# A change to a kernel

A Trainium2 kernel in Tile. Each change is traced through the code before it is run; then its result is given, and at the end why.

## The inputs

The reference program's inputs, by name, type and shape:

~~~text
L0_attn_hidden_states: float32 [16, 512, 256]
L0_attn_W_in: float32 [256, 1024]
L0_attn_conv_w: float32 [4, 512]
L0_attn_conv_b: float32 [512]
L0_attn_W_x: float32 [512, 48]
L0_attn_W_dt: float32 [16, 512]
L0_attn_b_dt: float32 [512]
L0_attn_A_log: float32 [512, 16]
L0_attn_D: float32 [512]
L0_attn_W_out: float32 [512, 256]
L0_ffn_w_gate: float32 [704, 256]
L0_ffn_w_up: float32 [704, 256]
L0_ffn_w_down: float32 [256, 704]
L1_attn_Wq: float32 [256, 256]
L1_attn_bq: float32 [256]
L1_attn_Wk: float32 [256, 256]
L1_attn_bk: float32 [256]
L1_attn_Wv: float32 [256, 256]
L1_attn_bv: float32 [256]
L1_attn_Wo: float32 [256, 256]
L1_attn_bo: float32 [256]
L1_ffn_base_w: float32 [256, 256]
L1_ffn_base_b: float32 [256]
L1_ffn_lora_A: float32 [256, 8]
L1_ffn_lora_B: float32 [8, 8, 256]
L1_ffn_router_w: float32 [8, 256]
L1_ffn_router_b: float32 [8]
~~~

## The kernel

This version passes the check below. Parts that the changes do not touch are left out, as marked.

~~~python
import itertools
from contextlib import ExitStack
import concourse.bass as bass
import concourse.tile as tile
from concourse import mybir
from concourse._compat import with_exitstack
from concourse.masks import make_identity
F32 = mybir.dt.float32
BF16 = mybir.dt.bfloat16
AF = mybir.ActivationFunctionType
ALU = mybir.AluOpType
AX = mybir.AxisListType
PSUM = bass.MemoryType.PSUM
P = 128
NB, SEQ, D = 16, 512, 256
NC4 = SEQ // P
KD = D // P
# ... lines 18 to 21 left out
NDC = DI // P
NS = 16
DTR = 16
DCONV = 4
NH, HD = 16, 16
NE, NR = 8, 8
NX = NE * NR + 1
# ... lines 29 to 62 left out
):
    nc = tc.nc
    const = ctx.enter_context(tc.tile_pool(name="const", bufs=1))
    ident = const.tile([P, P], F32, name="ident")
# ... lines 67 to 69 left out
    eps = const.tile([P, 1], F32, name="eps")
    nc.gpsimd.memset(eps, EPS)
    xs = []
# ... lines 73 to 82 left out
    def store_x(b):
        nc.sync.dma_start(out=out[b].rearrange("(c p) d -> p c d", p=P), in_=xs[b])
    def layernorm(b):
        x = xs[b]
        st = lnp.tile([P, NC4, 6], F32, name="st", tag="st")
        mv = lnp.tile([P, NC4, 2], F32, name="mv", tag="mv")
        for c in range(NC4):
            nc.vector.bn_stats(out=st[:, c, :], in_=x[:, c, :])
            nc.vector.bn_aggr(out=mv[:, c, :], in_=st[:, c, :])
        sd = lnp.tile([P, NC4], F32, name="sd", tag="sd")
        nc.scalar.activation(sd, mv[:, :, 1], AF.Sqrt, bias=eps)
        rs = lnp.tile([P, NC4], F32, name="rs", tag="rs")
        nc.vector.reciprocal(rs, sd)
        xh = lnp.tile([P, NC4, D], F32, name="xh", tag="xh")
        for c in range(NC4):
            nc.vector.tensor_scalar(
                xh[:, c, :], x[:, c, :], mv[:, c, 0:1], rs[:, c : c + 1],
                op0=ALU.subtract, op1=ALU.mult,
            )
        return xh
    def transpose_seq(xh, dst, psum_pool, tag, order=lambda ins: ins):
        for k in range(KD):
            pt = psum_pool.tile([P, SEQ], F32, name="pt", tag=tag)
            for c in range(NC4):
                order(nc.tensor.transpose(
# ... lines 108 to 113 stand in the diff
        s3 = src.rearrange("p (n k) -> p n k", k=BLK)
        d3 = dst.rearrange("p (n k) -> p n k", k=BLK)
        ns = pool.tile([P, nb], F32, name="ns", tag="q_ns")
        nc.vector.tensor_reduce(
            ns, s3, axis=AX.X, op=ALU.max, apply_absolute_value=True
        )
        nc.vector.tensor_scalar(ns, ns, -1.0 / 6.0, -1e-12, op0=ALU.mult, op1=ALU.min)
        ri = pool.tile([P, nb], F32, name="ri", tag="q_ri")
        nc.vector.reciprocal(ri, ns)
# ... lines 123 to 125 left out
        nc.vector.tensor_tensor(
            v3, s3, ri.unsqueeze(2).to_broadcast([P, nb, BLK]), op=ALU.mult
        )
        c = pool.tile([P, n], F32, name="c", tag="q_c")
        nc.scalar.activation(c, v, AF.Abs, scale=BIG)
        yield
        nc.vector.scalar_tensor_tensor(v, c, 1.5 * BIG, v, op0=ALU.max, op1=ALU.add)
        nc.vector.scalar_tensor_tensor(v, c, 1.5 * BIG, v, op0=ALU.max, op1=ALU.subtract)
        nc.vector.tensor_tensor(
            d3, v3, ns.unsqueeze(2).to_broadcast([P, nb, BLK]), op=ALU.mult
# ... lines 136 to 142 left out
    def ffn_phase(weights, src, dst, prepare=None, raws=(), keep=()):
        wgT, wuT, wdT = weights
        HF = DFF // 2
        with tc.tile_pool(name="f", bufs=2) as fp, tc.tile_pool(
            name="f_ps", bufs=2, space=PSUM
        ) as ps:
            xTs, hs, hqs = {}, {}, {}
# ... lines 150 to 173 left out
            def turn_up(q, dst):
                n = DFF // P
                for k in range(KD):
                    pt = ps.tile([P, 4, P], F32, name="pt", tag="tr")
# ... lines 178 to 184 left out
                pt = ps.tile([P, 4, P], F32, name="pt", tag="tr")
# ... lines 186 to 194 left out
            def turn_down(q, dst):
# ... lines 196 to 202 left out
                for f in range(KF):
                    pt = ps.tile([P, 4, P], F32, name="pt", tag="tr")
# ... lines 205 to 213 left out
            def make_x(b, xh=None):
                if xh is None:
                    xh = layernorm(b)
                xq = fp.tile([P, NC4, D], F32, name="xq", tag="xq")
                yield from quantise(
                    fp, xh.rearrange("p c d -> p (c d)"),
# ... lines 220 to 222 left out
                xT = fp.tile([P, KD, SEQ], F32, name="xT", tag="xT")
                transpose_seq(xq, xT, ps, "tr")
                xTs[b] = xT
            def make_h(b, pair, j):
                xT, h = xTs[b], hs[b, pair]
                c = pair * 2 + j
                for half in range(2):
                    h0 = j * DFF + half * HF
                    f0 = half * HF + (64 if j == 0 else 0)
                    g = ps.tile([P, HF], F32, name="g", tag="g")
                    u = ps.tile([P, HF], F32, name="u", tag="u")
                    for dst, w in ((g, wgT), (u, wuT)):
                        for k in range(KD):
                            nc.tensor.matmul(
                                dst, lhsT=xT[:, k, c * P : (c + 1) * P],
# ... lines 238 to 244 stand in the diff
                hq = fp.tile([P, 2 * DFF], F32, name="hq", tag="hq")
                hqs[b, pair] = hq
                yield from quantise(fp, h, hq, 2 * DFF)
            def make_o(b, pair, j):
                hq = hqs[b, pair]
                n = DFF // P
                f0 = j * (n + 1) * P
                hT = fp.tile([P, n, P], F32, name="hT", tag="hT")
                pt = ps.tile([P, 4, P], F32, name="pt", tag="tr")
                for f in range(4):
                    nc.tensor.transpose(
                        pt[:, f, :], hq[:, f0 + f * P : f0 + (f + 1) * P], ident
                    )
                nc.scalar.copy(hT[:, :4, :], pt)
                pt = ps.tile([P, 4, P], F32, name="pt", tag="tr")
                nc.tensor.transpose(pt[:, 0, :], hq[:, f0 + 4 * P : f0 + n * P], ident)
                if j == 0:
                    nc.tensor.transpose(pt[:, 1, :], hq[:, n * P : (n + 1) * P], ident)
                    rest = fp.tile([P, P], F32, name="rest", tag="rest")
                    nc.scalar.copy(rest, pt[:, 1, :])
                    open_o[b, pair] = [rest]
                nc.scalar.copy(hT[:, 4, :], pt[:, 0, :])
                o = ps.tile([P, D], F32, name="o", tag="o")
                for f in range(n):
                    last = nc.tensor.matmul(
# ... lines 270 to 281 left out
                for j, o in enumerate(os):
                    xc = xs[b][:, pair * 2 + j, :]
# ... lines 284 to 287 left out
            if raws:
# ... lines 289 to 296 left out
                first = make_x(0)
# ... lines 298 to 303 left out
            else:
                first = make_x(0, xs[0])
# ... lines 306 to 310 left out
            ahead = iter(())
            for n in range(len(units) + 2):
                H = units[n] if n < len(units) else None
                Q = units[n - 1] if 0 <= n - 1 < len(units) else None
                O = units[n - 2] if n >= 2 else None
                if H and H[1] == 0:
                    if H[0] + 3 < NB:
                        load_x(H[0] + 3, src and src[H[0] + 3])
                    ahead = make_x(H[0] + 1) if H[0] + 1 < NB else iter(())
# ... lines 320 to 343 left out
    def mamba_weights(mw):
# ... lines 345 to 393 left out
        with tc.tile_pool(name="mt", bufs=1) as mt:
            ct = mt.tile([P, NDC, DCONV], F32, name="ct")
# ... lines 396 to 404 left out
        for i in range(2):
            w["xp"].append(mw.tile([P, SEQ], F32, name=f"xp{i}"))
        w["xT"] = mw.tile([P, KD, SEQ], F32, name="xT")
        return w
    def mamba_phase(w, src, dst):
        with tc.tile_pool(name="m1", bufs=1) as m1, tc.tile_pool(
            name="m2", bufs=2
        ) as m2, tc.tile_pool(name="m_da", bufs=1, space=PSUM) as ps_da, tc.tile_pool(
            name="m_h", bufs=1, space=PSUM
        ) as ps_h, tc.tile_pool(name="m_y", bufs=1, space=PSUM) as ps_y, tc.tile_pool(
            name="m_ps", bufs=1, space=PSUM
        ) as ps, tc.tile_pool(name="m_d", bufs=2, space=bass.MemoryType.DRAM) as md:
# ... lines 417 to 443 left out
            spare = [y0, h0[:, 0, :], h0[:, 1, :]]
            turns = 0
            def mm():
# ... lines 447 to 450 left out
                return ps.tile([P, SEQ], F32, name="p", tag="mm")
# ... lines 452 to 470 left out
            def stats(b):
                st = m1.tile([P, NC4, 6], F32, name="st", tag="st", bufs=2)
                mv = m1.tile([P, NC4, 2], F32, name="mv", tag="mv", bufs=3)
# ... lines 474 to 482 left out
            def norm_scale(b):
                mv = norms[b]
                r, v, g, nm = (
# ... lines 486 to 503 left out
            def normalise(b, c0):
                r, nm = norms[b]
# ... lines 506 to 511 left out
            def prepare(b):
# ... lines 513 to 515 left out
                def turn(k):
                    p = mm()
                    for c in range(NC4):
                        tc.keep_in_program_order(nc.tensor.transpose(
                            p[:, c * P : (c + 1) * P], xh[:, c, k * P : (k + 1) * P], ident
                        ))
                    return p
# ... lines 523 to 539 left out
                def to_xp(c, p):
# ... lines 541 to 544 left out
                    xc = md.tile([4, 32, SEQ], F32, name="xc", tag="xc", bufs=4)
# ... lines 546 to 552 left out
                def to_u(c, p):
                    act(
                        us[c // 2][:, c % 2, :], p, AF.Identity,
                        bias=w["cb"][:, c : c + 1],
                    )
                xT = w["xT"]
                if b:
                    xh = xns.pop(b)
# ... lines 561 to 640 left out
                scale = norm_scale(b + 1)
# ... lines 642 to 702 left out
            def accumulate(b, c, k, g):
                if k == 0:
                    ys.append(ps_y.tile([P, SEQ], F32, name="y", tag="y"))
# ... lines 706 to 744 left out
            for t in range(STEPS * NB):
                b, c, k = where(t)
                s = t % STEPS
                if s == 0:
                    ahead = prepare(b + 1) if b + 1 < NB else close()
# ... lines 750 to 770 left out
                C = rows[b, k][:, :, 1, :]
# ... lines 772 to 785 left out
            finish_mult(*done.pop())
            for half in range(2):
                for _ in out_half(NB - 1, half):
                    pass
    def lora_weights(wpool):
        W = D + NE + NR
        wx = wpool.tile([P, KD, W], F32, name="lw_x")
        nc.sync.dma_start(
            out=wx[:, :, :D], in_=base_wT.rearrange("(k p) f -> p k f", p=P)
        )
        nc.sync.dma_start(
            out=wx[:, :, D : D + NE], in_=router_wT.rearrange("(k p) f -> p k f", p=P)
        )
        nc.sync.dma_start(
            out=wx[:, :, D + NE :], in_=lora_A.rearrange("(k p) f -> p k f", p=P)
        )
        nc.vector.tensor_scalar(wx[:, :, :D], wx[:, :, :D], 0.5, None, op0=ALU.mult)
        lb = wpool.tile([NX, D], F32, name="lw_B")
        nc.sync.dma_start(out=lb[: NE * NR, :], in_=lora_B.rearrange("e r d -> (e r) d"))
        nc.sync.dma_start(out=lb[NE * NR :, :], in_=base_b.unsqueeze(0))
        nc.vector.tensor_scalar(
            lb[NE * NR :, :], lb[NE * NR :, :], 0.5, None, op0=ALU.mult
        )
        br = wpool.tile([P, NE + NR], F32, name="lw_br")
# ... lines 810 to 940 stand in the diff
        HV = HD + 1
        VW = NH * HV + 16
        EOFF = (0, 512, 1024, 896)
        EW = 1280
        PEAK = (((3, 0),), ((2, 0),), ((1, 0), (0, 2 * P)))
        WEIGH = ((0,), (1,), (2, 3))
        wp, qs, ks, mxs, vas, qms, const, pools = {}, [], [], [], [], {}, {}, {}
        def constants(aw):
            for name, w in (("q", Wq), ("k", Wk), ("v", Wv), ("o", Wo)):
                t = aw.tile([P, KD, D], F32, name=f"w{name}")
                nc.sync.dma_start(out=t, in_=w.rearrange("(k p) f -> p k f", p=P))
                wp[name] = t
            bvb = aw.tile([P, D], F32, name="bvb")
            nc.sync.dma_start(out=bvb, in_=bv.unsqueeze(0).to_broadcast([P, D]))
            bob = aw.tile([P, D], F32, name="bob")
            nc.sync.dma_start(out=bob, in_=bo.unsqueeze(0).to_broadcast([P, D]))
            yield
            bq_t = aw.tile([P, KD], F32, name="bq_t")
            nc.sync.dma_start(out=bq_t, in_=bq.rearrange("(k p) -> p k", p=P))
            nc.vector.tensor_scalar(bq_t, bq_t, 0.25, None, op0=ALU.mult)
            bk_t = aw.tile([P, KD], F32, name="bk_t")
            nc.sync.dma_start(out=bk_t, in_=bk.rearrange("(k p) -> p k", p=P))
            prow = aw.tile([P, 1], F32, name="prow")
            nc.gpsimd.iota(
                prow, pattern=[[0, 1]], base=0, channel_multiplier=1,
# ... lines 966 to 989 left out
            for i in range(2):
                for j in range(NJ):
# ... lines 992 to 997 left out
                    nc.vector.tensor_scalar(
                        k, pos, slope[:, j : j + 1], neg_m, op0=ALU.mult, op1=ALU.add
                    )
                    ks.append(k)
                    yield
            id16 = aw.tile([P, P], BF16, name="id16")
            nc.vector.tensor_copy(id16, ident)
            mask = aw.tile([P, 2 * P], BF16, name="mask")
            nc.vector.memset(mask, 0.0)
            for i in range(2):
                square = mask[:, i * P : (i + 1) * P]
                nc.gpsimd.affine_select(
                    out=square, in_=square, compare_op=ALU.is_ge,
                    fill=MASKED, base=0, pattern=[[-1, P]], channel_multiplier=1,
                )
            mask_k = aw.tile([P, 2, P], BF16, name="mask_k")
            nc.vector.memset(mask_k, 0.0)
            for i in range(2):
                nc.gpsimd.affine_select(
                    out=mask_k[:, i, :], in_=mask_k[:, i, :], compare_op=ALU.is_ge,
                    fill=MASKED, base=0, pattern=[[1, P]], channel_multiplier=-1,
                )
            yield
            for r in range(3):
                if r < 2:
                    mx = aw.tile([P, NC4, 4, 32], F32, name=f"mx{r}")
# ... lines 1024 to 1031 stand in the diff
            )
        def at(b, j):
            return (b % 2) * NJ + j
        def matmul(out, **kw):
            tc.keep_in_program_order(nc.tensor.matmul(out, **kw))
        def transpose(out, in_):
            tc.keep_in_program_order(nc.tensor.transpose(out, in_, ident))
        def project(b):
            x = xs[b]
            ap, ps = pools["sbuf"], pools["psum"]
            st = ap.tile([P, NC4, 6], F32, name="st", tag="st")
            mv = ap.tile([P, NC4, 2], F32, name="mv", tag="mv")
            for c in range(NC4):
                nc.vector.bn_stats(out=st[:, c, :], in_=x[:, c, :])
                nc.vector.bn_aggr(out=mv[:, c, :], in_=st[:, c, :])
            v = ap.tile([P, NC4], F32, name="v", tag="v")
            g = ap.tile([P, NC4], F32, name="g", tag="g")
            rs = ap.tile([P, NC4], F32, name="rs", tag="rs")
            nc.vector.tensor_scalar(v, mv[:, :, 1], EPS, None, op0=ALU.add)
            with tc.issue_after(const["exp"].ins):
                nc.scalar.activation(rs, v, AF.Ln)
            nc.scalar.activation(rs, rs, AF.Exp, scale=-0.5)
            for _ in range(2):
                nc.vector.tensor_tensor(g, rs, v, op=ALU.mult)
                nc.vector.scalar_tensor_tensor(
                    g, g, -0.5, rs, op0=ALU.mult, op1=ALU.mult
                )
                nc.vector.scalar_tensor_tensor(
                    rs, g, 1.5, rs, op0=ALU.add, op1=ALU.mult
                )
            xh = ap.tile([P, NC4, D], F32, name="xh", tag="xh", bufs=1)
            for c in range(NC4):
                nc.vector.tensor_scalar(
                    xh[:, c, :], x[:, c, :], mv[:, c, 0:1], rs[:, c : c + 1],
                    op0=ALU.subtract, op1=ALU.mult,
                )
            yield 0, False
            xT = ap.tile([P, KD, SEQ], F32, name="xT", tag="xT", bufs=1)
            for k in range(KD):
                p = ps.tile([P, SEQ], F32, name="p", tag="mm")
                for c in range(NC4):
                    transpose(
                        p[:, c * P : (c + 1) * P], xh[:, c, k * P : (k + 1) * P]
# ... lines 1075 to 1095 stand in the diff
                            rhs=xT[:, k, :], start=(k == 0), stop=(k == KD - 1),
# ... lines 1097 to 1105 stand in the diff
                        )
                    else:
                        nc.vector.tensor_scalar(
                            r, p, bk_t[:, m : m + 1], None, op0=ALU.add
                        )
                    for h in range(8):
                        i, j = h % 4, 2 * m + h // 4
                        nc.sync.dma_start(
                            out=ring[at(b, j)][32 * i : 32 * i + HD, :],
                            in_=r[HD * h : HD * (h + 1), :],
# ... lines 1116 to 1122 stand in the diff
                        matmul(
                            p[:, c, :], lhsT=xT[:, k, t * P : (t + 1) * P],
                            rhs=wp["v"][:, k, :], start=(k == 0), stop=(k == KD - 1),
# ... lines 1126 to 1134 stand in the diff
                    p.rearrange("p c (h e) -> p c h e", e=HD),
                    bvb.rearrange("p (h e) -> p h e", e=HD).unsqueeze(1).to_broadcast(
                        [P, 2, NH, HD]
                    ),
                    op=ALU.add,
                )
                xc = x[:, 2 * half : 2 * half + 2, :]
                with tc.issue_after(values.ins):
                    nc.vector.tensor_tensor(
                        xc, xc, bob.unsqueeze(1).to_broadcast([P, 2, D]), op=ALU.add
                    )
                yield 3, False
        def peak_score(b, j, part, pair, s):
            q, k = qs[at(b, j)], ks[at(b, j)]
# ... lines 1149 to 1160 left out
        def peak_max(b, j, part, pair, s):
            mx = mxs[(b * NJ + j) % 2]
# ... lines 1163 to 1173 left out
        def peak_rows(b, j):
            mx = mxs[(b * NJ + j) % 2]
            ap, ps = pools["sbuf"], pools["psum"]
# ... lines 1177 to 1214 left out
        def apply(b, j, eT, o):
            va = vas[b % 3]
# ... lines 1217 to 1225 left out
        def divide(j, o, os):
            ap, ps = pools["sbuf"], pools["psum"]
# ... lines 1228 to 1244 left out
        def close(b, os):
            ap, ps = pools["sbuf"], pools["psum"]
            oT = ap.tile([P, KD, SEQ], F32, name="oTk", tag="oTk", bufs=1)
            for k in range(KD):
                p = ps.tile([P, SEQ], F32, name="p", tag="mm")
# ... lines 1250 to 1253 left out
                nc.scalar.copy(oT[:, k, :], p)
                yield 2, False
            for half in range(2):
                r = ps.tile([P, 2, D], F32, name="r", tag="mm")
                for c in range(2):
                    t = 2 * half + c
                    for k in range(KD):
                        matmul(
                            r[:, c, :], lhsT=oT[:, k, t * P : (t + 1) * P],
                            rhs=wp["o"][:, k, :], start=(k == 0), stop=(k == KD - 1),
                        )
                    if c == 0:
                        yield 3, True
                xc = xs[b][:, 2 * half : 2 * half + 2, :]
# ... lines 1268 to 1286 stand in the diff
                half = [False, False]
                def aside(cost, last):
                    nonlocal owed
                    owed += cost
                    source, empty = 0, 0
                    while owed > 0 or (last and any(half)):
                        if any(half):
                            source = half.index(True)
                        if source == 0:
                            got = next(side[0], None) if side else None
                            if got is None and side:
                                side.pop(0)
                                continue
                        else:
                            got = next(ahead, None)
                        if got is None:
                            empty += 1
                            if empty == 2:
                                owed = 0
                                break
                        else:
                            empty = 0
                            owed -= got[0]
                            half[source] = got[1]
# ... lines 1311 to 1322 stand in the diff
                    for n in (NC4 * NX, NC4 * (NE + NR), NC4 * NE, NC4):
                        got.append(four[3][:, o : o + n])
                        o += n
                    return got
                def mix_norm(b):
                    x = xs[b]
                    st = ap.tile([P, NC4, 6], F32, name="st", tag="st")
                    mv = ap.tile([P, NC4, 2], F32, name="mv", tag="mv")
                    for c in range(NC4):
                        nc.vector.bn_stats(out=st[:, c, :], in_=x[:, c, :])
                        nc.vector.bn_aggr(out=mv[:, c, :], in_=st[:, c, :])
                    v = ap.tile([P, NC4], F32, name="v", tag="v")
                    g = ap.tile([P, NC4], F32, name="g", tag="g")
                    rs = ap.tile([P, NC4], F32, name="rs", tag="rs")
                    nc.vector.tensor_scalar(v, mv[:, :, 1], EPS, None, op0=ALU.add)
                    with tc.issue_after(const["exp"].ins):
                        nc.scalar.activation(rs, v, AF.Ln)
                    nc.scalar.activation(rs, rs, AF.Exp, scale=-0.5)
                    for _ in range(2):
                        nc.gpsimd.tensor_tensor(g, rs, v, op=ALU.mult)
                        nc.gpsimd.tensor_tensor(g, g, rs, op=ALU.mult)
                        nc.gpsimd.tensor_scalar(
# ... lines 1345 to 1351 stand in the diff
                        xh = ap.tile([P, NC4, D], F32, name="xh", tag="xh", bufs=1)
                    else:
                        xh = ap.tile([P, KD, SEQ], F32, name="xT", tag="xT", bufs=1)
                        xh = xh.rearrange("p k s -> p (k s)").rearrange(
# ... lines 1356 to 1362 stand in the diff
                            )
                            continue
                        nc.scalar.activation(
                            xh[:, c, :], x[:, c, :], AF.Identity,
                            bias=g[:, c : c + 1], scale=rs[:, c : c + 1],
                        )
                    xhs[b] = xh
                def mix_turn(b):
                    xT = parts(b)[:KD]
                    for k in range(KD):
                        p = ps.tile([P, SEQ], F32, name="p", tag="mm")
                        for c in range(NC4):
                            transpose(
                                p[:, c * P : (c + 1) * P],
                                xhs[b][:, c, k * P : (k + 1) * P],
                            )
                        nc.scalar.copy(xT[k], p)
                        yield 2, False
                def mix_base(b):
                    W = D + NE + NR
                    *xT, _, cb, s, ex, mx = parts(b)
                    cb = cb.rearrange("p (c n) -> p c n", c=NC4)
                    s = s.rearrange("p (c n) -> p c n", c=NC4)
                    ex = ex.rearrange("p (c n) -> p c n", c=NC4)
# ... lines 1387 to 1393 stand in the diff
                        else:
                            o = ps_s.tile([P, 2, SEQ], F32, name="s", tag="sp", bufs=2)
                        for j in range(m):
                            c = c0 + j
                            for k in range(KD):
                                matmul(
                                    o[:, j, :W], lhsT=xT[k][:, c * P : (c + 1) * P],
                                    rhs=wx[:, k, :], start=(k == 0), stop=(k == KD - 1),
# ... lines 1402 to 1404 left out
                        nc.vector.tensor_tensor(
                            s[:, c0 : c0 + m, :], o[:, :, D:W],
                            br.unsqueeze(1).to_broadcast([P, m, NE + NR]), op=ALU.add,
                        )
                        xc = xs[b][:, c0 : c0 + m, :]
                        nc.vector.tensor_tensor(xc, xc, o[:, :, :D], op=ALU.add)
                        if c0 < NC4 - m:
                            yield 3, False
                    lg, mid = s[:, :, :NE], s[:, :, NE:]
                    nc.vector.tensor_reduce(mx, lg, axis=AX.X, op=ALU.max)
                    nc.vector.tensor_tensor(
                        ex, lg, mx.unsqueeze(2).to_broadcast([P, NC4, NE]),
                        op=ALU.subtract,
# ... lines 1418 to 1421 left out
                    gt = ap.tile([P, NC4, NE], BF16, name="gt", tag="gt", bufs=1)
                    nc.vector.tensor_tensor(
                        gt, ex, mx.unsqueeze(2).to_broadcast([P, NC4, NE]), op=ALU.mult
                    )
                    nc.vector.tensor_tensor(
                        cb[:, :, : NE * NR].rearrange("p c (e r) -> p c e r", e=NE),
                        gt.unsqueeze(3).to_broadcast([P, NC4, NE, NR]),
                        mid.unsqueeze(2).to_broadcast([P, NC4, NE, NR]), op=ALU.mult,
                    )
                    yield 3, False
                def mix_experts(b):
                    *_, cT, cb, s, ex, mx = parts(b)
                    cb = cb.rearrange("p (c n) -> p c n", c=NC4)
                    p = ps.tile([P, SEQ], F32, name="p", tag="mm")
                    for c in range(NC4):
                        transpose(p[:NX, c * P : (c + 1) * P], cb[:, c, :])
                    nc.scalar.copy(cT[:NX, :], p[:NX, :])
                    yield 2, False
                    for half_ in range(2):
                        o = ps.tile([P, 2, D], F32, name="r", tag="mm")
                        for j in range(2):
                            c = 2 * half_ + j
                            matmul(
                                o[:, j, :], lhsT=cT[:NX, c * P : (c + 1) * P], rhs=lb,
                                start=True, stop=True,
# ... lines 1447 to 1453 stand in the diff
                    for b in range(2):
                        yield from mix_turn(b)
                        mix_norm(b + 2)
                    for b in range(2):
# ... lines 1458 to 1477 stand in the diff
                    C = units[u - 1] if 0 <= u - 1 < len(units) else None
                    Dn = units[u - 2] if u >= 2 else None
# ... lines 1480 to 1486 stand in the diff
                        mix_norm(0)
                        mix_norm(1)
                    for n, (part, pair) in enumerate(steps):
                        W = C if n else Dn
                        wpart, wpair = steps[n - 1]
                        turns = []
                        if A:
                            sp = ps_s.tile([P, 2, SEQ], F32, name="s", tag="sp", bufs=2)
                            turns.append(peak_score(*A, part, pair, sp))
                        if W:
                            sw = ps_s.tile([P, 2, SEQ], F32, name="s", tag="sw")
                            turns.append(weigh_score(*W, wpart, wpair, sw))
                        while turns:
                            turns = [t for t in turns if next(t, turns) is not turns]
                        if W:
                            weigh_exp(*W, wpart, wpair, sw, eTs[W])
                        if A:
                            peak_max(*A, part, pair, sp)
                        if n == 0:
                            if C:
                                peak_rows(*C)
                                eTs[C] = ap.tile([P, 4, EW], F32, name="eT", tag="eT")
                            if Dn:
                                if Dn[1] == 0:
                                    oss[Dn[0]] = ap.tile([P, NC4, D], F32, name="os", tag="os")
                                o = ps.tile([P, SEQ], F32, name="o", tag="mm")
                                apply(*Dn, eTs.pop(Dn), o)
                                side.append(divide(Dn[1], o, oss[Dn[0]]))
                                next(side[-1])
# ... lines 1516 to 1523 stand in the diff
                        elif n:
                            owed += over / 4
                        if n:
                            aside((4 if n == 1 else 3) if A else 5, n == 5)
                while side:
                    aside(4, True)
                for _ in ahead:
                    pass
    fd = ctx.enter_context(
        tc.tile_pool(name="fd", bufs=1, space=bass.MemoryType.DRAM)
    )
    xd, xe = (
        [fd.tile([P, NC4, D], F32, name=f"{n}{b}") for b in range(NB)] for n in ("xd", "xe")
    )
    with tc.tile_pool(name="mw", bufs=1) as mw:
        with tc.tile_pool(name="x", bufs=1) as xp, tc.tile_pool(
            name="fw", bufs=1
        ) as fw, tc.tile_pool(name="ln", bufs=2) as lnp:
            hold_x(xp)
            weights = ffn_weights(fw)
            kept = [
                fd.tile([P, t.shape[1], t.shape[2]], F32, name=f"wd{i}")
                for i, t in enumerate(weights)
# ... lines 1547 to 1553 left out
    xp = ctx.enter_context(tc.tile_pool(name="x2", bufs=1))
# ... lines 1555 to 1557 left out
    with tc.tile_pool(name="fw2", bufs=1) as fw, tc.tile_pool(
        name="ln2", bufs=2
    ) as lnp:
        weights = []
# ... lines 1562 to 1566 left out
    lw = ctx.enter_context(tc.tile_pool(name="lw", bufs=1))
    weights = lora_weights(lw)
# ... lines 1569 to 1600 left out
def kernel(**inputs):
# ... lines 1602 to 1608 left out
    for name in _INS:
# ... lines 1610 to 1612 left out
        args.append(
            nc.dram_tensor(
# ... lines 1615 to 1617 left out
    for i, (shape, dtype) in enumerate(_OUTS):
        dt = _mybir.dt.from_np(_np.dtype(dtype))
        args.append(nc.dram_tensor(f"out_{i}_dram", shape, dt, kind="ExternalOutput").ap())
# ... lines 1621 to 1625 left out
~~~

## The check

Each version is built for the chip and then run in the instruction-level simulator with its race detector on. The run must end, and the outputs must be finite and agree with the reference within bounds. A version can fail by a data race, a semaphore race, a deadlock, NaN or inf, wrong values, a read of memory that it has not written, or a refusal by the build. The simulator fills memory that was never written with NaN and refuses most reads of bytes that still belong to an earlier tile. Tile gives a tile its slot at its first write; tiles of one tag take their slots in the order in which the code first writes them, while other ready work may be reordered; a deadlock over slots is found when the kernel is built. The race detector takes semaphore waits and drains, with what follows from them, as order. Queue order serves between TensorE's matmuls and transposes, except in the row-tile case below; on another engine it does not order a compute instruction's write after an earlier compute instruction's read, whatever the distance. It also counts as data races, when nothing orders them, two engines on one PSUM bank and 32-partition quadrant, reads included; two matmuls from different row tiles of one tiling mode into one bank and quadrant; and two Pool instructions in which different Q7 cores both read or both write the same 16 partitions, the cores being counted from each operand's start partition. A wait on an engine's compute instruction covers its earlier compute instructions. Most reads of SBUF or PSUM bytes last written under another tensor's name are refused, padding included.

## Change 1, to the kernel above

~~~diff
--- before.py
+++ after.py
@@ -108,6 +108,7 @@
                     pt[:, c * P : (c + 1) * P], xh[:, c, k * P : (k + 1) * P], ident
                 ))
             nc.scalar.copy(dst[:, k, :], pt)
+    silu = []
     BIG = float(2 ** 22)
     def quantise(pool, src, dst, n):
         nb = n // BLK
@@ -238,7 +239,7 @@
                                 rhs=w[:, k, f0 : f0 + HF], start=(k == 0), stop=(k == KD - 1),
                             )
                     sl = fp.tile([P, HF], F32, name="sl", tag="sl", bufs=3)
-                    nc.scalar.activation(sl, g, AF.Silu)
+                    silu.append(nc.scalar.activation(sl, g, AF.Silu))
                     nc.vector.tensor_tensor(h[:, h0 : h0 + HF], sl, u, op=ALU.mult)
             def quantise_h(b, pair):
                 h = hs.pop((b, pair))
@@ -810,131 +811,6 @@
         nc.vector.memset(br, 0.0)
         nc.sync.dma_start(out=br[:, :NE], in_=router_b.unsqueeze(0).to_broadcast([P, NE]))
         return wx, lb, br
-    def lora_phase(weights, last, beside=None, heads=None):
-        wx, lb, br = weights
-        W = D + NE + NR
-        with tc.tile_pool(name="l", bufs=2) as lp, tc.tile_pool(
-            name="l_b", bufs=2, space=PSUM
-        ) as ps_b, tc.tile_pool(name="l_ps", bufs=2, space=PSUM) as ps:
-            xhs, xTs, copies = {}, {}, []
-            cbs = []
-            for i in range(3):
-                cb = lp.tile([P, NC4, NX], F32, name=f"cb{i}", tag=f"cb{i}", bufs=1)
-                nc.gpsimd.memset(cb[:, :, NE * NR :], 1.0)
-                cbs.append(cb)
-            def norm(b):
-                x = xs[b]
-                st = lp.tile([P, NC4, 6], F32, name="st", tag="st")
-                mv = lp.tile([P, NC4, 2], F32, name="mv", tag="mv")
-                for c in range(NC4):
-                    nc.vector.bn_stats(out=st[:, c, :], in_=x[:, c, :])
-                    nc.vector.bn_aggr(out=mv[:, c, :], in_=st[:, c, :])
-                sd = lp.tile([P, NC4], F32, name="sd", tag="sd")
-                nc.scalar.activation(sd, mv[:, :, 1], AF.Sqrt, bias=eps)
-                rs = lp.tile([P, NC4], F32, name="rs", tag="rs")
-                nc.vector.reciprocal(rs, sd)
-                nm = lp.tile([P, NC4], F32, name="nm", tag="nm")
-                nc.vector.scalar_tensor_tensor(
-                    nm, mv[:, :, 0], -1.0, rs, op0=ALU.mult, op1=ALU.mult
-                )
-                xh = lp.tile([P, NC4, D], F32, name="xh", tag="xh")
-                for c in range(NC4):
-                    nc.scalar.activation(
-                        xh[:, c, :], x[:, c, :], AF.Identity,
-                        bias=nm[:, c : c + 1], scale=rs[:, c : c + 1],
-                    )
-                xhs[b] = xh
-            def turn(b):
-                xT = lp.tile([P, KD, SEQ], F32, name="xT", tag="xT")
-                transpose_seq(xhs.pop(b), xT, ps, "tr")
-                xTs[b] = xT
-            def base(b):
-                xT = xTs.pop(b)
-                s = lp.tile([P, NC4, NE + NR], F32, name="s", tag="s")
-                for half in range(2):
-                    o = ps_b.tile([P, 2, SEQ], F32, name="ob", tag="ob")
-                    for j in range(2):
-                        c = 2 * half + j
-                        for k in range(KD):
-                            nc.tensor.matmul(
-                                o[:, j, :W], lhsT=xT[:, k, c * P : (c + 1) * P],
-                                rhs=wx[:, k, :], start=(k == 0), stop=(k == KD - 1),
-                            )
-                    nc.vector.tensor_tensor(
-                        s[:, 2 * half : 2 * half + 2, :], o[:, :, D:W],
-                        br.unsqueeze(1).to_broadcast([P, 2, NE + NR]), op=ALU.add,
-                    )
-                    xc = xs[b][:, 2 * half : 2 * half + 2, :]
-                    nc.vector.tensor_tensor(xc, xc, o[:, :, :D], op=ALU.add)
-                lg, mid = s[:, :, :NE], s[:, :, NE:]
-                mx = lp.tile([P, NC4], F32, name="mx", tag="mx")
-                nc.vector.tensor_reduce(mx, lg, axis=AX.X, op=ALU.max)
-                ex = lp.tile([P, NC4, NE], F32, name="ex", tag="ex")
-                nc.vector.tensor_tensor(
-                    ex, lg, mx.unsqueeze(2).to_broadcast([P, NC4, NE]), op=ALU.subtract
-                )
-                nc.scalar.activation(ex, ex, AF.Exp)
-                nc.vector.tensor_reduce(mx, ex, axis=AX.X, op=ALU.add)
-                nc.vector.reciprocal(mx, mx)
-                gt = lp.tile([P, NC4, NE], BF16, name="gt", tag="gt")
-                nc.vector.tensor_tensor(
-                    gt, ex, mx.unsqueeze(2).to_broadcast([P, NC4, NE]), op=ALU.mult
-                )
-                cb = cbs[b % 3]
-                nc.vector.tensor_tensor(
-                    cb[:, :, : NE * NR].rearrange("p c (e r) -> p c e r", e=NE),
-                    gt.unsqueeze(3).to_broadcast([P, NC4, NE, NR]),
-                    mid.unsqueeze(2).to_broadcast([P, NC4, NE, NR]), op=ALU.mult,
-                )
-            def experts(b):
-                cb = cbs[b % 3]
-                pt = ps.tile([P, SEQ], F32, name="ct", tag="tr")
-                for c in range(NC4):
-                    nc.tensor.transpose(
-                        pt[:NX, c * P : (c + 1) * P], cb[:, c, :], ident
-                    )
-                cT = lp.tile([NX, SEQ], F32, name="cT", tag="cT")
-                copies.append(nc.scalar.copy(cT, pt[:NX, :]))
-                for half in range(2):
-                    o = ps.tile([P, 2, D], F32, name="o", tag="o")
-                    for j in range(2):
-                        c = 2 * half + j
-                        nc.tensor.matmul(
-                            o[:, j, :], lhsT=cT[:, c * P : (c + 1) * P], rhs=lb,
-                            start=True, stop=True,
-                        )
-                    xc = xs[b][:, 2 * half : 2 * half + 2, :]
-                    nc.vector.tensor_tensor(xc, xc, o, op=ALU.add)
-                if last:
-                    store_x(b)
-            for b in range(NB + 3):
-                if 0 <= b - 3:
-                    experts(b - 3)
-                if 0 <= b - 2 < NB:
-                    base(b - 2)
-                if 0 <= b - 1 < NB:
-                    turn(b - 1)
-                if b < NB:
-                    norm(b)
-                if heads is not None:
-                    if 0 < b < NB:
-                        next(beside, None)
-                        if b % 2:
-                            next(beside, None)
-                    if b == NB - 1:
-                        for _ in beside:
-                            pass
-                    if b == NB:
-                        norm(0)
-                    if b == NB + 1:
-                        turn(0)
-                        first = heads(0, xTs.pop(0), None, ps, "tr", nc.tensor.matmul)
-                        for _ in range(4):
-                            next(first)
-                    if b == NB + 2:
-                        for _ in first:
-                            pass
-        return copies[-1]
     def attn_phase(weights):
         RS, RM = HD, HD + 1
         NJ = NH // 4
@@ -1024,8 +900,7 @@
                     nc.gpsimd.memset(mx, 0.0)
                     mxs.append(mx)
                 va = aw.tile([P, NC4, VW], F32, name=f"va{r}")
-                if r == 0:
-                    nc.gpsimd.memset(va, 1.0)
+                nc.gpsimd.memset(va, 1.0)
                 vas.append(va)
             const.update(
                 bvb=bvb, bob=bob, bq_t=bq_t, bk_t=bk_t, id16=id16, mask=mask, mask_k=mask_k
@@ -1075,21 +950,10 @@
                     )
                 nc.scalar.copy(xT[:, k, :], p)
                 yield 2, False
-            yield from heads(b, xT, ap, ps, "mm", matmul)
-        def heads(b, xT, ap, ps, tag, matmul):
-            x = xs[b]
-            spare = iter(())
-            if ap is None:
-                spare = iter(
-                    [
-                        va.rearrange("p c w -> p (c w)")[:, i * SEQ : (i + 1) * SEQ]
-                        for va in vas[1:] for i in range(2)
-                    ]
-                )
             bvb, bob, bq_t, bk_t = (const[n] for n in ("bvb", "bob", "bq_t", "bk_t"))
             for m in range(KD):
                 for name, ring in (("q", qs), ("k", ks)):
-                    p = ps.tile([P, SEQ], F32, name="p", tag=tag)
+                    p = ps.tile([P, SEQ], F32, name="p", tag="mm")
                     for k in range(KD):
                         matmul(
                             p, lhsT=wp[name][:, k, m * P : (m + 1) * P],
@@ -1097,9 +961,7 @@
                         )
                         if k == 0:
                             yield 3, True
-                    r = next(spare, None)
-                    if r is None:
-                        r = ap.tile([P, SEQ], F32, name=f"{name}u", tag=f"{name}u")
+                    r = ap.tile([P, SEQ], F32, name=f"{name}u", tag=f"{name}u")
                     if name == "q":
                         nc.scalar.activation(
                             r, p, AF.Identity, bias=bq_t[:, m : m + 1], scale=0.25
@@ -1116,7 +978,7 @@
                         )
                     yield 3, False
             for half in range(2):
-                p = ps.tile([P, 2, D], F32, name="p", tag=tag)
+                p = ps.tile([P, 2, D], F32, name="p", tag="mm")
                 for c in range(2):
                     t = 2 * half + c
                     for k in range(KD):
@@ -1126,9 +988,6 @@
                         )
                     if c == 0:
                         yield 3, True
-                if ap is None and half == 0:
-                    for va in vas[1:]:
-                        nc.gpsimd.memset(va, 1.0)
                 dst = vas[b % 3][:, 2 * half : 2 * half + 2, : NH * HV]
                 values = nc.vector.tensor_tensor(
                     dst.rearrange("p c (h e) -> p c h e", e=HV)[:, :, :, :HD],
@@ -1268,19 +1127,17 @@
                 nc.vector.tensor_tensor(xc, xc, r, op=ALU.add)
                 yield 3, False
         with tc.tile_pool(name="aw", bufs=1) as aw:
-            behind = lora_phase(weights, False, constants(aw), heads)
             with tc.tile_pool(name="a", bufs=2) as ap, tc.tile_pool(
                 name="a_s", bufs=1, space=PSUM
             ) as ps_s, tc.tile_pool(name="a_ps", bufs=2, space=PSUM) as ps:
                 pools.update(sbuf=ap, psum=ps)
-                with tc.issue_after(behind.ins):
+                with tc.issue_after(silu[-1].ins):
                     const["exp"] = nc.scalar.preload_act_table_set("natural_log_exp_and_others")
                 units = [(b, j) for b in range(NB) for j in range(NJ)]
-                coming = {}
+                coming, none_left = {}, iter(())
                 def begin(b):
                     coming[b] = project(b)
                     next(coming[b])
-                begin(1)
                 ahead = iter(())
                 eTs, oss, side = {}, {}, []
                 owed = 0
@@ -1311,12 +1168,12 @@
                         source = 1 - source
                 wx, lb, br = weights
                 rows_of, xhs, started = [], {}, set()
-                free = [t for j in range(NJ) for t in (qs[at(NB - 2, j)], ks[at(NB - 2, j)])]
+                free = []
                 def parts(b):
-                    if b % 4 < 2:
+                    if free and b % 4 < 2:
                         four = free[4 * (b % 2) : 4 * (b % 2) + 4]
                     else:
-                        e = rows_of[0].rearrange("p i w -> p (i w)")
+                        e = rows_of[b % 4 // 2].rearrange("p i w -> p (i w)")
                         o = 2048 * (b % 2)
                         four = [e[:, o + SEQ * i : o + SEQ * (i + 1)] for i in range(4)]
                     o, got = 0, four[:3]
@@ -1345,7 +1202,7 @@
                             g, g, -0.5, 1.5, op0=ALU.mult, op1=ALU.add
                         )
                         nc.gpsimd.tensor_tensor(rs, rs, g, op=ALU.mult)
-                    if b >= 4:
+                    if b >= 4 or not free:
                         nc.gpsimd.tensor_tensor(g, mv[:, :, 0], rs, op=ALU.mult)
                         nc.gpsimd.tensor_scalar(g, g, -1.0, None, op0=ALU.mult)
                     if b % 2 == 0:
@@ -1356,7 +1213,7 @@
                             "p (c d) -> p c d", c=NC4
                         )
                     for c in range(NC4):
-                        if b < 4:
+                        if b < 4 and free:
                             nc.vector.tensor_scalar(
                                 xh[:, c, :], x[:, c, :], mv[:, c, 0:1],
                                 rs[:, c : c + 1], op0=ALU.subtract, op1=ALU.mult,
@@ -1387,7 +1244,7 @@
                     if b % 4 not in started:
                         started.add(b % 4)
                         nc.gpsimd.memset(cb[:, :, NE * NR :], 1.0)
-                    m = 1 if b < 2 else 2
+                    m = 1 if b < 2 and free else 2
                     for c0 in range(0, NC4, m):
                         if m == 1:
                             o = ps.tile([P, 1, SEQ], F32, name="p", tag="mm")
@@ -1447,7 +1304,7 @@
                             )
                         xc = xs[b][:, 2 * half_ : 2 * half_ + 2, :]
                         nc.vector.tensor_tensor(xc, xc, o, op=ALU.add)
-                        if half_ == 1:
+                        if half_ == 1 and free:
                             store_x(b)
                         yield 3, False
                 def mix_first():
@@ -1458,20 +1315,36 @@
                         yield from mix_base(b)
                     for b in range(2):
                         yield from mix_experts(b)
-                def mix_rest():
-                    for n in range(3, NB + 4):
+                def mix_rounds(first):
+                    for n in range(first + 1, NB + 4):
                         none = iter(())
                         turn = mix_turn(n - 1) if n - 1 < NB else none
-                        base = mix_base(n - 2) if 2 <= n - 2 < NB else none
-                        expert = mix_experts(n - 4) if 2 <= n - 4 else none
-                        if 4 <= n < NB:
+                        base = mix_base(n - 2) if first <= n - 2 < NB else none
+                        expert = mix_experts(n - 4) if first <= n - 4 else none
+                        if first + 2 <= n < NB:
                             mix_norm(n)
+                        if not free:
+                            if n < NB:
+                                next(making, None)
+                            if n == NB:
+                                begin(0)
                         for of in (
                             turn, base, base, expert, turn, base, expert, base, expert
                         ):
                             got = next(of, None)
                             if got is not None:
                                 yield got
+                making = constants(aw)
+                for _ in range(2):
+                    rows_of.append(ap.tile([P, 4, EW], F32, name="eT", tag="eT"))
+                mix_norm(0)
+                mix_norm(1)
+                for _ in mix_rounds(0):
+                    next(coming.get(0, none_left), None)
+                for _ in coming.pop(0):
+                    pass
+                started.clear()
+                begin(1)
                 steps = [(part, pair) for part in range(3) for pair in range(2)]
                 for u in range(len(units) + 2):
                     A = units[u] if u < len(units) else None
@@ -1480,7 +1353,11 @@
                     if A and A[1] == 0:
                         for _ in ahead:
                             pass
-                        ahead = coming.pop(A[0] + 1, None) or mix_first()
+                        ahead = coming.pop(A[0] + 1, None)
+                        if ahead is None:
+                            for j in range(NJ):
+                                free.extend((qs[at(NB - 2, j)], ks[at(NB - 2, j)]))
+                            ahead = mix_first()
                     if A and A[1] == 2 and A[0] + 2 < NB:
                         begin(A[0] + 2)
                     if A == (NB - 1, 0):
@@ -1516,8 +1393,8 @@
                                 if Dn[1] == NJ - 1:
                                     side.append(close(Dn[0], oss.pop(Dn[0])))
                         if u == len(units) and n == 0:
-                            rows_of.append(ap.tile([P, 4, EW], F32, name="eT", tag="eT"))
-                            ahead = itertools.chain(ahead, mix_rest())
+                            rows_of[1] = ap.tile([P, 4, EW], F32, name="eT", tag="eT")
+                            ahead = itertools.chain(ahead, mix_rounds(2))
                         if n == 1:
                             over = min(owed, 0)
                             owed -= over
~~~

### Trace

1. The diff, hunk by hunk.
 - `silu = []` is added, and each Silu activation is appended.
 - `lora_phase` is removed, with its pools `l`, `l_b`, `l_ps` and its `behind` return.
 - All three `va` tiles get `memset(va, 1.0)` in `constants`.
 - `heads` is folded into `project`: tag "mm", and `r` comes from `ap` tags `qu`/`ku`. The `spare` views of `vas[1:]` and the late memset go.
 - `issue_after(silu[-1].ins)` now guards the table preload.
 - `free` starts empty. `parts` picks `rows_of[b % 4 // 2]` when `free` is empty. `mix_norm`, `mix_base` and `mix_experts` branch on `free`.
 - `mix_rest` becomes `mix_rounds(first)`, used with 0 and 2. Two `eT` tiles are allocated up front, `started` is cleared, and `free` is filled at the last batch.
 - `rows_of.append` becomes `rows_of[1] = `.

2. Generator scheduling in `mix_rounds(0)`: n runs 1..19. At n=1, turn is mix_turn(0), base needs 0 <= -1 and is none, expert is none, and `first + 2 <= n` fails, so norms 0 and 1 come from the two direct calls. At n=2, turn(1), base(0), norm(2). At n=3, turn(2), base(1), norm(3). At n=4, turn(3), base(2), expert(0), norm(4). At n=19, turn none, base none (17 is not < 16), expert(15). Batch coverage is 0..15 for all four stages.

3. Are the generators exhausted? mix_turn yields twice and is asked twice. mix_base with m=2 yields at c0=0 and then once at the end, 2 yields, and is asked 4 times. If the omitted matmul lines yield per block (the `3, True` pattern), that makes 4. mix_experts yields once after the copy and once per half, 3, and is asked 3 times. The store line and all additions precede the last yield. Nothing needed lies after it.

4. Do the slots of `parts` collide? With `free` empty, b%4 = 0,1 use rows_of[0] at offsets 0 and 2048; b%4 = 2,3 use rows_of[1]. Each eT is 4*1280 = 5120 floats, and 2048+2048 = 4096 fits. four[3] holds 4*65 + 64 + 32 + 4 = 360 of 512. Batch b's expert runs at n=b+4 while turn(b+3) runs in that round, and turn(b+4) runs at n=b+5. Slot reuse is after expert(b). That closes by tile dependencies and order.

5. Norm buffers: xh for even b uses tag `xh` bufs=1, odd uses tag `xT` bufs=1. Norm(n) is called at the start of round n and turn(n-1) follows. Norm(n) writes the slot last held by b=n-2, whose turn ran at n-1. So the slot is released. `xhs[b]` for n-1 is the other tag. Closed.

6. `begin(0)` at n=16: `project(0)` advances to its first yield, after allocating xh (tag xh) and writing it. Norms end at n=15 (odd, tag xT). Tag xh was last norm(14), turned at n=15. At n=16 turn(15) reads tag xT through xhs[15]. project(0)'s second step allocates tag `xT` and writes copies there. The outer loop calls `next(coming.get(0, none_left))` after each item yielded. In round 16 the order is turn, base, base, expert, turn. After the first turn yield, project(0) allocates its xT tile and its first write, `nc.scalar.copy(xT[:,0,:], p)`, is emitted before mix_turn(15) k=1, which reads the old tile of tag xT with bufs=1. Is this so?

7. Follow it. Round 16, `begin(0)` executes inside the generator when it resumes, and project(0) reaches `yield 0, False`. Then `got = next(turn)`: mix_turn(15) k=0 runs its four transposes reading `xhs[15]`, the tile of tag `xT` since 15 % 2 = 1, then copies and yields. The consumer then calls next on coming[0]: the `xT = ap.tile(... tag="xT", bufs=1)` line, four transposes, the copy into xT k=0. That copy is the first write of the new xT tile, and its slot is held by mix tile 15 until its release, which depends on all accessors. mix_turn(15) k=1, four reads, is emitted only at the fifth position of the round.

8. Could the scheduler run the later reads first? The reads of k=1 are `transpose`, wrapped in `tc.keep_in_program_order`. The project's own transposes (k=0) precede them in TensorE order and do not need the xT slot; they need only a PSUM "mm" slot. Copy k=0 waits for the slot. The mix k=1 transposes come behind: base(14) matmuls and expert(12) lie between on TensorE, each taking a tag "mm" or "sp" PSUM slot, tag "mm" bufs=2.

9. Count tag "mm" (pool bufs=2) in code order after project copy k=0. project's p (slot held until its copy). Next in the round: base (sp tag), consumer: project k=1 p, tag mm, whose copy also writes xT and waits. Now both mm slots are held by project p tiles, whose copies wait for mix tile 15. After the second base, project's q matmul reads xT and takes another mm tile. Mix_turn(15) k=1 wants an mm tile after those; tiles of one tag are first written in code order, so it cannot get one before the copies. The copies wait for the xT slot, which waits for mix_turn(15) k=1. That is a cycle, if the yields fall as printed.

10. Check whether that count survives the left-out lines. Even with one project tile outstanding, the first q matmul reads xT through `keep_in_program_order` and sits ahead of mix_turn k=1 on TensorE. Project steps taken before turn k=1: after turn (k=0), after base, after base, after expert (if it yields). These are step 1 = copy k=0, step 2 = copy k=1, step 3 = q matmul k=0. The ordering alone closes a loop. Is xh assumption right: could odd batches use tag xh? The diff shows `if b % 2 == 0:` xh else `xT`.

11. Does the outer consumer really see `coming[0]` then? `coming.get(0, none_left)` is evaluated in the loop body after each yielded item, and begin(0) ran before round 16's first yield. n == NB is 16, `not free` is true. And turn at n=16 is mix_turn(15), as `n - 1 < NB` is 15 < 16. mix_turn's k=1 reads `xhs[b]`, the same tile. xh.rearrange is a view of it, with the tag xT slot.

12. Other places. `making` is advanced at n=1..15, 15 times; its yields are partly left out, so whether `constants` finishes cannot be counted fully: two printed yields plus 2*NJ = 8 in the ks loop plus one before `va`, 11, and more may be hidden. The `va` memsets precede `const.update`. mix_norm's `const["exp"]` is set before. `started.clear()` makes the ones column be rewritten after eTs reuse, which is right, and `rows_of[1]` is re-bound before use by b%4 = 2,3. The `silu` list holds instructions of the second FFN phase, earlier in program order.

13. Weighing. The slot loop in round 16 depends only on printed lines: tag `xT`, bufs=1, new tile's first write between two reads of the old one, with TensorE order pinned. It is found when the kernel is built, so it precedes any run. The chief doubt is that the interleaving is read from yields printed in part. The forecast is that the build meets a slot deadlock on `xT` between `project(0)` and `mix_turn(15)`.

Verdict before the run: it deadlocks (chance of passing: 7 in 100).

### Result

The version deadlocked.

~~~text
DeadlockException: Deadlock detected!
Tile xT_17833 (needed by I-17839, InstTensorCopy from kernel.py::951) is waiting for a slot of tag 'xT' (without tag= or offset=, a tile's tag is its name) of pool 'a' (bufs=1); all of that tag's slots are held by xT_17747.
Tile mv_19356 (needed by I-19358, InstBNStatsAggregate from kernel.py::921) is waiting for a slot of tag 'mv' (without tag= or offset=, a tile's tag is its name) of pool 'a' (bufs=2); all of that tag's slots are held by mv_18230, mv_18780.
Tile st_20507 (needed by I-20509, InstBNStats from kernel.py::920) is waiting for a slot of tag 'st' (without tag= or offset=, a tile's tag is its name) of pool 'a' (bufs=2); all of that tag's slots are held by st_19355, st_19931.
If the tiles on a line above must be live at the same time, raise bufs= for their tag or give some of them another tag.
  line 1498, in kernel: with _tile.TileContext(nc) as tc:
~~~

## Trying a fix

Steps 6 to 8 found it. Tile xT_17833 is the `xT` of `project(0)`; xT_17747, the one `bufs=1` slot, is the normalised batch 15, still unread by the second half of `mix_turn(15)`. The mv_19356 and st_20507 lines are likely followers of that stop.

~~~diff
--- before.py
+++ after.py
@@ -1327,5 +1327,5 @@
                             if n < NB:
                                 next(making, None)
-                            if n == NB:
+                            if n == NB + 1:
                                 begin(0)
                         for of in (
~~~

At n = 17 `mix_turn(15)` has been asked for both halves in round 16, so every reader of xT_17747 precedes the new `xT` in code and on TensorE. Rounds 17 to 19 still yield items beside `project(0)`, and `coming.pop(0)` drains the rest. The "mm" tag holds at most one half-built project tile beside one expert tile. The remaining risk is a second slot loop, or a race, hidden until now in the merged rounds. Chance of passing: 83 in 100.

The patched version passed the check.

The pass confirms that starting `project(0)` in round 17 breaks the loop and that the `mv` and `st` waits were followers; the patched version was not run on a chip. It cures the fault: the new `xT` now comes after both halves of `mix_turn(15)`. What it gives up is the overlap of `project(0)` with round 16. Calling `begin(0)` after the inner `for of` loop of that round would likely serve too, but was not run.

## Why change 1 failed

The rule that decides the case comes from the check: tiles of one tag are first written in the order in which the code writes them, and a tile gets its slot at its first write. With one slot, the old tile's last read must not wait for that write. Here the write is a ScalarE copy, and the read stands on TensorE behind the q matmul, which needs the copy's result; the "mm" slots, taken in code order by tiles whose copies wait for `xT`, close the loop as well. Before the change, `lora_phase` took its tiles from its own pools `l`, `l_b` and `l_ps`, and `mix_first` ran only after `project(NB - 1)` was drained.

On a chip. The build stops while the instructions are being ordered, so no program exists and nothing reaches a chip.

The trace in hindsight. Steps 6 to 11 decided it, and what they say of round 16 holds. Step 12 is false in "two printed yields plus 2*NJ = 8 in the ks loop plus one before `va`, 11": the printed yields of `constants` are one after `bob`, 8 in the `ks` loop and one before the `va` loop, 10. Its open doubt, whether 15 advances of `making` suffice, rests on left-out lines; the patched version keeps those calls and passes, so no fault there fails the check. Step 3's count of `mix_base` yields also rests on left-out lines, but two printed ones are enough for the order used.

To carry over. When a generator is started while another still reads a tile of a bufs=1 tag that both use, list the steps in code order. If the new tile's first write comes before the old tile's last read, check that the read does not depend on that write, be it through data, a pinned queue or the slot order of another tag. Placing the write after the last read avoids the question.
